# A change to a kernel

A Trainium2 kernel in Tile for eight cores. Each change is traced through the code before it is run; then its result is given, and at the end why.

## The inputs

From the reference program:

~~~python
kernel_name = 'mk_recurrent_d1_jaxref_r8_1de646'
_drawn_inputs = setup_float32
def setup_float32(seed: int=0):
    np.random.seed(seed)
    _w = jnp.asarray
    def _L0_attn_setup():
        import jax, jax.numpy as jnp
        import numpy as np
        import math
        B, S, D, H = (4, 256, 128, 16)
        DK = D // H
        key = jax.random.key(0)
        ks = jax.random.split(key, 5)
        scale = 1.0 / math.sqrt(D)
        return {'x': jax.random.normal(ks[0], (B, S, D), dtype=jnp.float32), 'Wv': jax.random.normal(ks[1], (D, D), dtype=jnp.float32) * scale, 'bv': jax.random.normal(ks[2], (D,), dtype=jnp.float32) * scale, 'Wo': jax.random.normal(ks[3], (D, D), dtype=jnp.float32) * scale, 'bo': jax.random.normal(ks[4], (D,), dtype=jnp.float32) * scale}
    _L0_attn_in = _L0_attn_setup()
    def _L0_ffn_setup():
        import jax, jax.numpy as jnp
        import numpy as np
        E = 8
        TOP_K = 2
        LN_EPS = 1e-05
        def _layernorm(x, g, b):
            mu = jnp.mean(x, axis=-1, keepdims=True)
            var = jnp.var(x, axis=-1, keepdims=True)
            return (x - mu) * jax.lax.rsqrt(var + LN_EPS) * g + b
        key = jax.random.key(0)
        ks = jax.random.split(key, 4)
        B, T, H, HF = (4, 256, 128, 256)
        s_in = 1.0 / np.sqrt(H)
        s_hid = 1.0 / np.sqrt(HF)
        return {'x': jax.random.normal(ks[0], (B, T, H), dtype=jnp.float32), 'ln_g': jnp.ones((H,), dtype=jnp.float32), 'ln_b': jnp.zeros((H,), dtype=jnp.float32), 'rW': jax.random.normal(ks[1], (H, E), dtype=jnp.float32) * s_in, 'rb': jnp.zeros((E,), dtype=jnp.float32), 'W1': jax.random.normal(ks[2], (E, H, HF), dtype=jnp.float32) * s_in, 'b1': jnp.zeros((E, HF), dtype=jnp.float32), 'W2': jax.random.normal(ks[3], (E, HF, H), dtype=jnp.float32) * s_hid, 'b2': jnp.zeros((E, H), dtype=jnp.float32)}
    _L0_ffn_in = _L0_ffn_setup()
    _d = {'L0_attn_x': _L0_attn_in['x'], 'L0_attn_Wv': _L0_attn_in['Wv'], 'L0_attn_bv': _L0_attn_in['bv'], 'L0_attn_Wo': _L0_attn_in['Wo'], 'L0_attn_bo': _L0_attn_in['bo'], 'L0_ffn_ln_g': _L0_ffn_in['ln_g'], 'L0_ffn_ln_b': _L0_ffn_in['ln_b'], 'L0_ffn_rW': _L0_ffn_in['rW'], 'L0_ffn_rb': _L0_ffn_in['rb'], 'L0_ffn_W1': _L0_ffn_in['W1'], 'L0_ffn_b1': _L0_ffn_in['b1'], 'L0_ffn_W2': _L0_ffn_in['W2'], 'L0_ffn_b2': _L0_ffn_in['b2']}
    _x0 = _d['L0_attn_x']
    _d['L0_attn_x'] = jax.random.normal(jax.random.fold_in(jax.random.key(0), 1), (4, 1024, 128), dtype=_x0.dtype)
    del _x0
    return _d
def setup_float32(seed=0):
    import zlib
    import numpy as np
    out = dict(_drawn_inputs(seed))
    spreads = {'L0_ffn_ln_g': (1.0, 0.2),
     'L0_ffn_ln_b': (0.0, 0.1),
     'L0_ffn_rb': (0.0, 0.1),
     'L0_ffn_b1': (0.0, 0.292),
     'L0_ffn_b2': (0.0, 0.1)}
    factors = {}
    for name, (base, spread) in spreads.items():
        noise = np.random.default_rng([zlib.crc32(name.encode()), seed]).standard_normal(out[name].shape)
        drawn = base * np.exp(spread * noise) if base else spread * noise
        out[name] = jnp.asarray(drawn.astype(out[name].dtype))
    for name, factor in factors.items():
        out[name] = (out[name] * factor).astype(out[name].dtype)
    return out
def setup_inputs():
    return {k: jnp.asarray(v).astype(jnp.bfloat16) for k, v in setup_float32(0).items()}
~~~

## The kernel

This version passes the check below.

~~~python
import contextlib
import math
import concourse.bass as bass
from concourse import masks, mybir
from concourse.libnrt import (
    PhysicalAddress,
    get_dma_mask_from_physical,
    logical_to_physical_core_id,
)
from concourse.kernels.custom_comms.operand import DstId, remote_transfer
BF = mybir.dt.bfloat16
F32 = mybir.dt.float32
U32 = mybir.dt.uint32
AF = mybir.ActivationFunctionType
ALU = mybir.AluOpType
AX = mybir.AxisListType
ENG = mybir.EngineType
NODE = 128
EPS = 1e-5
SCALE = 1.0 / math.sqrt(8.0)
SHIFT = 40.0
SAFE = 110.0
_LO = [[(0, 0, 4)], [(1, 1, 3), (3, 3, 1)]]
_HI = [[(0, 4, 4)], [(1, 4, 4)], [(2, 4, 4)], [(3, 4, 4)]]
_MID = [[(2, 2, 2), (6, 6, 2)]]
_END = [[(4, 4, 4)], [(5, 5, 3), (7, 7, 1)]]
ORDER = [_LO + _MID + _HI + _END, _HI + _END + _MID + _LO]
NSTEP = 9
SLOTS = [(1, 0), (2, 0), (3, 0), (4, 0), (5, 0), (6, 0), (7, 0), (5, 1), (6, 1), (7, 1)]
NROWS = [1, 4, 4, 4, 4, 4, 4, 1, 4, 4]
def input_shard_spec():
    return {
        "L0_attn_x": (("core_a", "core_b"), None, None),
        "L0_attn_Wv": ("hbm", None),
        "L0_attn_bv": ("hbm",),
    }
def _phys(logical, parity):
    return logical_to_physical_core_id(logical, parity, trn_type="TRN2")
def _same_map():
    return all(_phys(c, 0) == _phys(c, 1) for c in range(NODE))
def _mask(ps, pd, n, taken=0):
    free = get_dma_mask_from_physical(ps, pd) & ~taken
    mine = [e for e in range(16) if free >> e & 1][:n]
    assert len(mine) == n
    return sum(1 << e for e in mine)
def _send(arm, rank, src, dst, sem, n, taken=0):
    lg = arm.logical % NODE
    pd = _phys(lg - lg % 8 + rank, arm.node_id_4 & 1)
    mask = _mask(arm.pa.phys, pd, n, taken)
    pa = PhysicalAddress.from_phys(pd)
    return (
        remote_transfer(
            dst_ids=[DstId(rid=pa.rid, pnc=pa.pnc)],
            dma_engine_mask=mask,
            remote_sem=sem,
            src=src,
            dst=dst,
        ),
        mask,
    )
def kernel(tc, ins, outs):
    nc = tc.nc
    out = outs[0]
    arms_n = NODE if _same_map() else 4 * NODE
    x = ins["L0_attn_x"]
    W1, W2 = ins["L0_ffn_W1"], ins["L0_ffn_W2"]
    Wo = ins["L0_attn_Wo"]
    with (
        tc.sbuf_pool(name="sb", bufs=1) as sb,
        tc.sbuf_pool(name="eb", bufs=16) as eb,
        tc.sbuf_pool(name="hb", bufs=6) as hbp,
        tc.psum_pool(name="ps", bufs=3) as ps,
        tc.psum_pool(name="pa", bufs=1) as pacc,
        tc.manual_schedule(engines={ENG.PE, ENG.Activation, ENG.DVE, ENG.Pool, ENG.SP}),
    ):
        V, G, A, P = nc.vector, nc.gpsimd, nc.scalar, nc.tensor
        def S(dtype=F32):
            return ps.tile([128, 1024 if dtype == F32 else 2048], dtype, tag="S", name="S")
        def bankA(shape, dtype=F32):
            return pacc.tile(shape, dtype, tag="A", name="bA")
        def bankB(shape, dtype=F32):
            return pacc.tile(shape, dtype, tag="B", name="bB")
        x_sb = sb.tile([128, 8, 128], BF, name="x_sb")
        for g, eng in ((0, nc.sync), (1, A)):
            eng.dma_start(
                out=x_sb[:, 4 * g : 4 * g + 4, :],
                in_=x[0, 512 * g : 512 * g + 512, :].rearrange("(p t) d -> p t d", t=4),
            )
        wv_sb = sb.tile([64, 128], BF, name="wv_sb")
        nc.sync.dma_start(out=wv_sb[:], in_=ins["L0_attn_Wv"][:, :])
        epsb = sb.tile([128, 1], F32, name="epsb")
        rows = sb.tile([32, 128], BF, name="rows")
        V.memset(rows[:], 0.0)
        V.memset(epsb[:], EPS)
        warm = sb.tile([128, 1], F32, name="warm")
        bv = ins["L0_attn_bv"]
        for q in range(2):
            A.dma_start(
                out=rows[q : q + 1, :].rearrange("o (j c) -> o j c", j=4)[:, :, 0:8],
                in_=bv[32 * q : 32 * q + 32].rearrange("(o j k) -> o j k", o=1, j=4),
            )
        A.activation(warm[:], epsb[:], AF.Sqrt)
        nc.sync.dma_start(out=rows[2:18, :], in_=ins["L0_ffn_b1"][:, :].rearrange("e (u f) -> (e u) f", u=2))
        nc.sync.dma_start(out=rows[18:19, :], in_=ins["L0_ffn_ln_g"][:].rearrange("(o d) -> o d", o=1))
        nc.sync.dma_start(out=rows[19:20, :], in_=ins["L0_ffn_ln_b"][:].rearrange("(o d) -> o d", o=1))
        bvb = sb.tile([128, 64], BF, name="bvb")
        nc.sync.dma_start(out=bvb[:], in_=bv[:].partition_broadcast(128))
        wo_sb = sb.tile([128, 128], BF, name="wo_sb")
        rw_sb = sb.tile([128, 8], BF, name="rw_sb")
        rbb = sb.tile([128, 8], BF, name="rbb")
        bob = sb.tile([128, 128], BF, name="bob")
        b2_sb = sb.tile([8, 128], BF, name="b2_sb")
        w1_sb = sb.tile([128, 8, 256], BF, name="w1_sb")
        w2_sb = sb.tile([128, 8, 2, 128], BF, name="w2_sb")
        nc.sync.dma_start(out=rw_sb[:], in_=ins["L0_ffn_rW"][:, :])
        nc.sync.dma_start(out=rbb[:], in_=ins["L0_ffn_rb"][:].partition_broadcast(128))
        nc.sync.dma_start(out=wo_sb[:], in_=Wo[:, :])
        nc.sync.dma_start(out=bob[:], in_=ins["L0_attn_bo"][:].partition_broadcast(128))
        nc.sync.dma_start(out=b2_sb[:], in_=ins["L0_ffn_b2"][:, :])
        ident = sb.tile([128, 128], BF, name="ident")
        masks.make_identity(nc, ident[:])
        wvp = sb.tile([128, 2, 4, 32], BF, name="wvp")
        V.memset(wvp[:], 0.0)
        zero = sb.tile([128, 512], BF, name="zero")
        V.memset(zero[:], 0.0)
        eps2 = sb.tile([128, 1], F32, name="eps2")
        V.memset(eps2[:], EPS * EPS)
        vaug = sb.tile([128, 8, 8, 9], BF, name="vaug")
        V.memset(vaug[:], 1.0)
        pid = G.partition_id()
        own0 = (pid % 2) * 4
        vbd_t = sb.tile([128, 28 * 4 * 72], BF, name="vbd")
        G.memset(vbd_t[:].bitcast(U32), 0)
        vbd = vbd_t[:].rearrange("p (a b j h k) -> p a b j h k", a=4, b=4, h=8, k=9)
        identf = sb.tile([128, 128], F32, name="identf")
        Ts, Tp = [], []
        for pr in range(4):
            T_t = sb.tile([128, 2 * 40 * 128], BF, name=f"T{pr}")
            Ts.append(T_t[:].rearrange("p (h s n e) -> p h s e n", h=2, n=128, e=2))
            Tp.append(T_t[:].bitcast(U32).rearrange("p (h s i c) -> p h s i c", h=2, i=4, c=32))
        def clear(pr):
            for s0 in (2, 16):
                G.memset(Tp[pr][:, :, s0 : s0 + 4, 2:4, :], 0)
        st = sb.tile([128, 8, 6], F32, name="st")
        mv = sb.tile([128, 8, 2], F32, name="mv")
        sd = sb.tile([128, 8, 2], F32, name="sd")
        mr = sb.tile([128, 8, 2], F32, name="mr")
        xn = sb.tile([128, 8, 128], BF, name="xn")
        xT = sb.tile([128, 1024], BF, name="xT")
        cols = sb.tile([128, 32], F32, name="cols")
        wvT = sb.tile([128, 64], BF, name="wvT")
        def bn(lo, hi):
            for i in range(lo, hi):
                V.bn_stats(st[:, i, :], x_sb[:, i, :])
        def aggr(lo, hi):
            for i in range(lo, hi):
                V.bn_aggr(mv[:, i, :], st[:, i, :])
            A.activation(sd[:, lo:hi, 0:1], mv[:, lo:hi, 1:2], AF.Sqrt, bias=epsb[:])
            A.activation(sd[:, lo:hi, 1:2], mv[:, lo:hi, 1:2], AF.Sqrt, scale=1.0 + EPS, bias=eps2[:])
        def norm(eng, i):
            eng.tensor_scalar(
                xn[:, i, :], x_sb[:, i, :], mv[:, i, 0:1], mr[:, i, 0:1], op0=ALU.subtract, op1=ALU.mult
            )
        pt = S(BF)
        pw = bankB([128, 96], BF)
        P.transpose(pw[:, 0:64], wv_sb[:], ident[0:64, 0:64])
        A.copy(wvp[:, :, :, 0:8], pw[:, 0:64].rearrange("p (q j k) -> p q j k", q=2, j=4))
        bn(0, 4)
        aggr(0, 4)
        A.copy(wvT[:], pw[:, 0:64])
        P.transpose(pw[:, 64:96], rows[:], ident[0:32, 0:32])
        A.copy(cols[:], pw[:, 64:96])
        bn(4, 8)
        V.reciprocal(mr[:, 0:4, 0:1], sd[:, 0:4, 0:1])
        aggr(4, 8)
        A.activation(warm[:], sd[:, 7, 0:1], AF.Exp, scale=0.0)
        for i, eng in enumerate((V, V, V, G)):
            norm(eng, i)
        for i in range(4):
            P.transpose(pt[:, 128 * i : 128 * i + 128], xn[:, i, :], ident[:])
        V.tensor_copy(xT[:, 0:512], pt[:, 0:512])
        V.reciprocal(mr[:, 4:8, 0:1], sd[:, 4:8, 0:1])
        V.reciprocal(mr[:, :, 1:2], sd[:, :, 1:2])
        norm(V, 4)
        norm(V, 5)
        pTa = sb.tile([128, 2048], BF, name="pTa")
        pT = [pTa[:, 0:1024], pTa[:, 1024:2048]]
        def proj(dst, q, c):
            P.matmul(
                dst,
                lhsT=wvp[:, q, :, :].rearrange("p j k -> p (j k)"),
                rhs=xT[:, 512 * c : 512 * c + 512],
                start=True,
                stop=True,
            )
        pp = bankA([128, 512])
        proj(pp[:], 0, 0)
        A.activation(pT[0][:, 0:512], pp[:], AF.Identity, bias=cols[:, 0:1])
        norm(V, 6)
        norm(V, 7)
        def second_half():
            ptB = bankB([128, 512], BF)
            for i in range(4):
                P.transpose(ptB[:, 128 * i : 128 * i + 128], xn[:, 4 + i, :], ident[:])
            V.tensor_copy(xT[:, 512:1024], ptB[:])
        def project_b(q, c, t):
            proj(t[:], q, c)
            V.tensor_scalar(
                pT[q][:, 512 * c : 512 * c + 512], t[:], cols[:, q : q + 1], None, op0=ALU.add
            )
        x_own = sb.tile([128, 4, 128], BF, name="x_own")
        mro = sb.tile([128, 4, 3], F32, name="mro")
        xno = sb.tile([128, 4, 128], F32, name="xno")
        zh = sb.tile([128, 4, 128], F32, name="zh")
        xnh = sb.tile([128, 4, 128], BF, name="xnh")
        zT = sb.tile([128, 512], F32, name="zT")
        zTb = sb.tile([128, 512], BF, name="zTb")
        zlo = sb.tile([128, 512], BF, name="zlo")
        wT = sb.tile([8, 512], BF, name="wT")
        wdr = nc.dram_tensor("wdr", [8, 512], BF)
        wb = sb.tile([128, 8, 512], BF, name="wb")
        woT = sb.tile([128, 128], BF, name="woT")
        fin = [sb.tile([128, 8, 256], BF, name=f"fin{c}") for c in range(2)]
        o_tok = sb.tile([128, 8, 8, 8], BF, name="o_tok")
        oT = sb.tile([128, 8, 2, 32], BF, name="oT")
        R = {}
        Es = {}
        def scores(n):
            q, s = divmod(n, NSTEP)
            tiles = [S(), S()]
            for j in range(4):
                o = 512 * (j % 2)
                for i, j0, w in ORDER[q][s]:
                    P.matmul(
                        tiles[j // 2][:, o : o + 128 * w],
                        lhsT=pT[q][32 * j : 32 * j + 32, 128 * i : 128 * i + 128],
                        rhs=pT[q][32 * j : 32 * j + 32, 128 * j0 : 128 * (j0 + w)],
                        start=True,
                        stop=True,
                        tile_position=(32 * j, 0),
                    )
                    o += 128 * w
            return tiles
        def exps(n, tiles):
            q, s = divmod(n, NSTEP)
            for pr in range(2):
                E = eb.tile([128, 1024], BF, tag="E", name="E")
                Es[n, pr] = E
                A.activation(E[:], tiles[pr][:], AF.Exp, scale=SCALE, bias=-SHIFT)
        def flips(n):
            q, s = divmod(n, NSTEP)
            for pr in range(2):
                E = Es[n, pr][:].bitcast(U32).rearrange("p (h n c) -> p h n c", h=2, c=32)
                o = 0
                for i, j0, w in ORDER[q][s]:
                    skip = 1 if j0 == i else 0
                    if w > skip:
                        slot = SLOTS.index((j0 + skip, i // 4))
                        V.transpose(
                            Tp[2 * q + pr][:, :, 2 * slot : 2 * (slot + w - skip), i % 4, :],
                            E[:, :, 2 * (o + skip) : 2 * (o + w), :],
                        )
                    o += w
        acc = {}
        def open_a(q, half):
            acc[q, half] = bankA([128, 512])
            P.matmul(acc[q, half][:], lhsT=ident[:], rhs=zero[:], start=True, stop=False, skip_group_check=True)
        def open_b(q):
            t = acc[q, "B"] = bankB([128, 4, 8, 9])
            P.matmul(
                t[:].rearrange("p a b c -> p (a b c)"), lhsT=ident[:], rhs=zero[:, 0:288],
                start=True, stop=False, skip_group_check=True,
            )
        def av(n, half):
            q, s = divmod(n, NSTEP)
            o = 0
            for i, j0, w in ORDER[q][s]:
                if j0 // 4 == half:
                    c = 128 * (j0 % 4)
                    for hq in range(4):
                        P.matmul(
                            acc[q, half][32 * hq : 32 * hq + 9, c : c + 128 * w],
                            lhsT=vaug[:, i, 4 * q + hq, :],
                            rhs=Es[n, hq // 2][:, 512 * (hq % 2) + o : 512 * (hq % 2) + o + 128 * w],
                            start=False,
                            stop=False,
                            tile_position=(0, 32 * hq),
                            skip_group_check=True,
                        )
                o += 128 * w
        def low(q, slot, heads=range(4)):
            j, gi = SLOTS[slot]
            nr = NROWS[slot]
            accB = acc[q, "B"][:].rearrange("p h (g a) k -> p h g a k", g=2)
            for hq in heads:
                for b in range(4):
                    P.matmul(
                        accB[0 : 32 * nr, hq, gi, :, :],
                        lhsT=Ts[2 * q + hq // 2][:, hq % 2, 2 * slot + b // 2, b % 2, 0 : 32 * nr],
                        rhs=vbd[:, :, b, j - 1, 4 * q + hq, :],
                        start=False,
                        stop=False,
                        skip_group_check=True,
                    )
        aT = [sb.tile([128, 512], BF, name=f"aT{c}") for c in range(2)]
        bsb = sb.tile([128, 4, 2, 4, 9], BF, name="bsb")
        def spill_a(q, half):
            V.tensor_copy(aT[half][:], acc[q, half][:])
        def spill_b(q):
            V.tensor_copy(bsb[:].rearrange("p a g h k -> p h g a k"), acc[q, "B"][:].rearrange("p h (g a) k -> p h g a k", g=2))
        def merge(q):
            accC = acc[q, "C"] = bankA([128, 4, 8, 9])
            P.matmul(
                accC[:].rearrange("p a b c -> p (a b c)"), lhsT=ident[:], rhs=zero[:, 0:288],
                start=True, stop=False, skip_group_check=True,
            )
            for i in range(8):
                P.matmul(
                    accC[:, :, i, :],
                    lhsT=aT[i // 4][:, 128 * (i % 4) : 128 * (i % 4) + 128],
                    rhs=ident[:].rearrange("p (h k) -> p h k", h=4)[:, :, 0:9],
                    start=False,
                    stop=False,
                    skip_group_check=True,
                )
            accg = accC[:].rearrange("p h (g i) k -> p g i h k", g=2)
            for gi in range(2):
                for i in range(4):
                    for a in range(4):
                        P.matmul(
                            accg[32 * a : 32 * a + 32, gi, i, :, :],
                            lhsT=ident[:, 32 * i : 32 * i + 32],
                            rhs=bsb[:, a, gi, :, :],
                            start=False,
                            stop=False,
                            tile_position=(0, 32 * a),
                            skip_group_check=True,
                        )
        def normalise(q):
            src = acc[q, "C"]
            rec = sb.tile([128, 4, 8, 1], F32, name=f"rec{q}")
            V.reciprocal(rec[:], src[:, :, :, 8:9])
            V.tensor_tensor(
                o_tok[:, 4 * q : 4 * q + 4, :, :],
                src[:, :, :, 0:8],
                rec[:].to_broadcast([128, 4, 8, 8]),
                op=ALU.mult,
            )
        def turn():
            po = R["po"] = bankA([64, 8, 128], BF)
            for h in range(8):
                P.transpose(po[:, h, :], o_tok[:, h, :, :].rearrange("p i k -> p (i k)"), ident[:])
        def turned(g):
            for m in range(4):
                V.tensor_copy(
                    oT[32 * m : 32 * m + 32, :, g, :],
                    R["po"][32 * g : 32 * g + 32, :, :].rearrange("k h (x m) -> k h m x", m=4)[:, :, m, :],
                )
        def b48(ap):
            return ap.to_broadcast([128, 4, 8])
        def own_norm():
            G.tensor_copy(mro[:, :, 0:1], mv[:, bass.ds(own0, 4), 0:1])
            G.tensor_copy(mro[:, :, 1:3], mr[:, bass.ds(own0, 4), :])
            G.tensor_copy(x_own[:], x_sb[:, bass.ds(own0, 4), :])
            for t in range(4):
                G.tensor_scalar(
                    zh[:, t, :], x_own[:, t, :], mro[:, t, 0:1], mro[:, t, 2:3], op0=ALU.subtract, op1=ALU.mult
                )
        def own_rest():
            for t in range(4):
                G.tensor_scalar(
                    xno[:, t, :], x_own[:, t, :], mro[:, t, 0:1], mro[:, t, 1:2], op0=ALU.subtract, op1=ALU.mult
                )
            G.tensor_copy(xnh[:], xno[:])
        def late_loads():
            nc.sync.dma_start(out=w1_sb[:], in_=W1[:, :, :].rearrange("e d f -> d e f"))
            nc.sync.dma_start(out=w2_sb[:], in_=W2[:, :, :].rearrange("e (u f) h -> f e u h", u=2))
        vdr = nc.dram_tensor("vdr", [128, 504], BF)
        def spread_v():
            nc.sync.dma_start(out=vdr[:, :], in_=vaug[:, 1:8, :, :].rearrange("p j h k -> p (j h k)"))
            for a in range(4):
                nc.sync.dma_start(
                    out=vbd_t[32 * a : 32 * a + 32, 2016 * a : 2016 * a + 2016].rearrange(
                        "m (u n) -> m u n", u=2
                    ),
                    in_=vdr[:, :].rearrange("(u m e) n -> m u (e n)", u=2, e=2),
                )
        def route_z():
            pz = bankB([128, 512])
            for t in range(4):
                P.transpose(pz[:, 128 * t : 128 * t + 128], zh[:, t, :], identf[:])
            V.tensor_scalar(zT[:], pz[:], cols[:, 18:19], cols[:, 19:20], op0=ALU.mult, op1=ALU.add)
            G.tensor_copy(zTb[:], zT[:])
            G.tensor_tensor(zlo[:], zT[:], zTb[:], op=ALU.subtract)
        def route_logits():
            pl = bankB([128, 4, 8])
            for t in range(4):
                c = slice(128 * t, 128 * t + 128)
                P.matmul(pl[:, t, :], lhsT=zTb[:, c], rhs=rw_sb[:], start=True, stop=False)
                P.matmul(pl[:, t, :], lhsT=zlo[:, c], rhs=rw_sb[:], start=False, stop=True)
            lg = R["lg"] = sb.tile([128, 4, 8], F32, name="lg")
            V.tensor_tensor(
                lg[:], pl[:], b48(rbb[:].rearrange("p (o e) -> p o e", o=1)), op=ALU.add
            )
            m = R["m"] = sb.tile([128, 4, 1], F32, name="m")
            V.tensor_reduce(m[:], lg[:], axis=AX.X, op=ALU.max)
            V.tensor_tensor(lg[:], lg[:], b48(m[:]), op=ALU.subtract)
        sq = xno[:].rearrange("p t (n k) -> p (t n) k", k=8)
        over = sb.tile([128, 1], BF, name="over")
        flag = sb.tile([1, 1], mybir.dt.int32, name="flag")
        def check_rows():
            vv = vaug[:, :, :, 0:8].rearrange("p i h k -> p (i h) k")
            G.tensor_tensor(sq, vv, vv, op=ALU.mult)
            for w in (4, 2, 1):
                G.tensor_tensor(sq[:, :, 0:w], sq[:, :, 0:w], sq[:, :, w : 2 * w], op=ALU.add)
        def check_max():
            top = sb.tile([128, 1], F32, name="top")
            V.tensor_reduce(top[:], sq[:, :, 0:1].rearrange("p n o -> p (n o)"), axis=AX.X, op=ALU.max)
            V.tensor_scalar(over[:], top[:], SAFE / SCALE, None, op0=ALU.is_gt)
        def check_flag():
            pf = bankA([1, 1])
            P.matmul(pf[:], lhsT=over[:], rhs=vaug[:, 0, 0, 8:9], start=True, stop=True)
            V.tensor_copy(flag[:], pf[:])
        def route_exp():
            ex = R["ex"] = sb.tile([128, 4, 8], F32, name="ex")
            A.activation(ex[:], R["lg"][:], AF.Exp)
        def route_prob():
            sm = sb.tile([128, 4, 1], F32, name="sm")
            V.tensor_reduce(sm[:], R["ex"][:], axis=AX.X, op=ALU.add)
            V.reciprocal(sm[:], sm[:])
            pr = R["pr"] = sb.tile([128, 4, 8], F32, name="pr")
            G.tensor_tensor(pr[:], R["ex"][:], b48(sm[:]), op=ALU.mult)
        tri = sb.tile([128, 8, 8], F32, name="tri")
        def route_tri():
            G.memset(tri[:], 1.0)
            G.affine_select(
                out=tri[:], in_=tri[:], pattern=[[1, 8], [-1, 8]], compare_op=ALU.is_gt, fill=0.0,
                base=0, channel_multiplier=0,
            )
        def route_cmp():
            pr = R["pr"]
            gt = R["gt"] = sb.tile([128, 4, 8, 8], F32, name="gt")
            eq = sb.tile([128, 4, 8, 8], F32, name="eq")
            mine = pr[:].rearrange("p t (e o) -> p t e o", o=1).to_broadcast([128, 4, 8, 8])
            other = pr[:].rearrange("p t (o e) -> p t o e", o=1).to_broadcast([128, 4, 8, 8])
            V.tensor_tensor(gt[:], other, mine, op=ALU.is_gt)
            V.tensor_tensor(eq[:], other, mine, op=ALU.is_equal)
            G.tensor_tensor(
                eq[:], eq[:],
                tri[:].rearrange("p (o e) f -> p o e f", o=1).to_broadcast([128, 4, 8, 8]), op=ALU.mult,
            )
            G.tensor_tensor(gt[:], gt[:], eq[:], op=ALU.add)
        def route_top():
            rank = sb.tile([128, 4, 8], F32, name="rank")
            V.tensor_reduce(rank[:], R["gt"][:], axis=AX.X, op=ALU.add)
            msk = R["msk"] = sb.tile([128, 4, 8], F32, name="msk")
            V.scalar_tensor_tensor(msk[:], rank[:], 1.5, R["pr"][:], op0=ALU.is_lt, op1=ALU.mult)
            dn = sb.tile([128, 4, 1], F32, name="dn")
            V.tensor_reduce(dn[:], msk[:], axis=AX.X, op=ALU.add)
            V.tensor_scalar(dn[:], dn[:], 1e-8, None, op0=ALU.max)
            V.reciprocal(dn[:], dn[:])
            wtok = R["wtok"] = sb.tile([128, 4, 8], BF, name="wtok")
            G.tensor_tensor(wtok[:], msk[:], b48(dn[:]), op=ALU.mult)
        def route_spread():
            pwt = bankA([128, 640], BF)
            for t in range(4):
                P.transpose(pwt[0:8, 128 * t : 128 * t + 128], R["wtok"][:, t, :], ident[:])
            P.transpose(pwt[:, 512:640], wo_sb[:], ident[:])
            V.tensor_copy(wT[:], pwt[0:8, 0:512])
            V.tensor_copy(woT[:], pwt[:, 512:640])
            nc.sync.dma_start(out=wdr[:, :], in_=wT[:])
            nc.sync.dma_start(
                out=wb[:].rearrange("p e n -> p (e n)"),
                in_=wdr[:, :].rearrange("e n -> (e n)").partition_broadcast(128),
            )
        def fallback():
            rv = nc.values_load(flag[0:1, 0:1], min_val=0, max_val=128)
            with tc.If(rv > 0):
                with tc.For_i(0, 16, 1) as n:
                    q4 = (n // 8) * 4
                    for j in range(4):
                        half = [bankA([128, 512]), bankB([128, 512])]
                        mx = hbp.tile([128, 2], F32, tag="mx", name="mx")
                        E = eb.tile([128, 2, 512], BF, tag="E", name="E")
                        row = slice(32 * j, 32 * j + 8)
                        qr = hbp.tile([8, 128], BF, tag="qr", name="qr", bufs=1)
                        ky = eb.tile([8, 1024], BF, tag="E", name="ky")
                        V.tensor_copy(qr[:], pTa[row, bass.ds(n * 128, 128)])
                        V.tensor_copy(ky[:], pTa[row, bass.ds((n // 8) * 1024, 1024)])
                        for c in range(2):
                            P.matmul(
                                half[c][:],
                                lhsT=qr[:],
                                rhs=ky[:, 512 * c : 512 * c + 512],
                                start=True,
                                stop=True,
                            )
                            V.tensor_reduce(mx[:, c : c + 1], half[c][:], axis=AX.X, op=ALU.max)
                        V.tensor_tensor(mx[:, 0:1], mx[:, 0:1], mx[:, 1:2], op=ALU.max)
                        V.tensor_scalar(mx[:, 0:1], mx[:, 0:1], -SCALE, None, op0=ALU.mult)
                        for c in range(2):
                            A.activation(E[:, c, :], half[c][:], AF.Exp, scale=SCALE, bias=mx[:, 0:1])
                        pe = bankA([128, 8, 128], BF)
                        for k in range(8):
                            P.transpose(pe[:, k, :], E[:, k // 4, 128 * (k % 4) : 128 * (k % 4) + 128], ident[:])
                        ET = eb.tile([128, 8, 128], BF, tag="E", name="ET")
                        V.tensor_copy(ET[:], pe[:])
                        oa = bankB([128, 9])
                        for k in range(8):
                            P.matmul(
                                oa[:],
                                lhsT=ET[:, k, :],
                                rhs=vaug[:, k, bass.ds(q4 + j, 1), :].rearrange("p o k -> p (o k)"),
                                start=(k == 0),
                                stop=(k == 7),
                            )
                        V.reciprocal(mx[:, 1:2], oa[:, 8:9])
                        V.tensor_scalar(
                            o_tok[:].rearrange("p h i k -> p (h i) k")[:, bass.ds((q4 + j) * 8 + n % 8, 1), :],
                            oa[:, 0:8].rearrange("p (o k) -> p o k", o=1),
                            mx[:, 1:2],
                            None,
                            op0=ALU.mult,
                        )
        with contextlib.ExitStack() as stack:
            lows = {0: [], 1: []}
            def run_lows(q, k):
                for _ in range(min(k, len(lows[q]))):
                    slot, hq = lows[q].pop(0)
                    low(q, slot, [hq])
            def add_lows(q, *slots):
                lows[q] += [(s, h) for s in slots for h in range(4)]
            def step(n, early=None, mid=None):
                t = scores(n)
                exps(n, t)
                if early:
                    early()
                flips(n)
            t = scores(0)
            exps(0, t)
            own_norm()
            second_half()
            G.tensor_copy(identf[:], ident[:])
            for pr in range(4):
                clear(pr)
            t = scores(1)
            exps(1, t)
            project_b(0, 1, bankA([128, 512]))
            pv = bankB([128, 8, 8, 8])
            for i in range(8):
                P.matmul(
                    pv[:, i, :, :], lhsT=xT[:, 128 * i : 128 * i + 128], rhs=wvT[:], start=True, stop=True
                )
            V.tensor_tensor(
                vaug[:, :, :, 0:8],
                pv[:],
                bvb[:].rearrange("p (o h k) -> p o h k", o=1, h=8).to_broadcast([128, 8, 8, 8]),
                op=ALU.add,
            )
            flips(0)
            spread_v()
            late_loads()
            t = scores(2)
            exps(2, t)
            project_b(1, 0, bankA([128, 512]))
            route_z()
            flips(1)
            t = scores(3)
            exps(3, t)
            project_b(1, 1, bankA([128, 512]))
            flips(2)
            check_rows()
            t = scores(4)
            exps(4, t)
            open_a(0, 0)
            av(0, 0)
            av(1, 0)
            av(2, 0)
            route_logits()
            flips(3)
            spill_a(0, 0)
            route_tri()
            t = scores(5)
            exps(5, t)
            route_exp()
            open_b(0)
            open_a(0, 1)
            av(2, 1)
            av(3, 1)
            flips(4)
            route_prob()
            t = scores(6)
            exps(6, t)
            flips(5)
            route_cmp()
            av(4, 1)
            add_lows(0, 0, 1, 2)
            run_lows(0, 8)
            t = scores(7)
            exps(7, t)
            flips(6)
            route_top()
            av(5, 1)
            add_lows(0, 3, 4, 5, 6)
            run_lows(0, 8)
            t = scores(8)
            exps(8, t)
            check_max()
            flips(7)
            av(6, 1)
            run_lows(0, 8)
            own_rest()
            t = scores(9)
            exps(9, t)
            flips(8)
            av(7, 1)
            add_lows(0, 7)
            run_lows(0, 8)
            t = scores(10)
            exps(10, t)
            av(8, 1)
            spill_a(0, 1)
            flips(9)
            add_lows(0, 8, 9)
            run_lows(0, 40)
            t = scores(11)
            exps(11, t)
            spill_b(0)
            flips(10)
            check_flag()
            route_spread()
            for c in range(2):
                G.memset(fin[c][:].rearrange("p r n -> p (r n)").bitcast(U32), 0)
            cc = stack.enter_context(
                tc.collective(replica_groups=[list(range(8))], shared_outs=[fin[0][:], fin[1][:]], sems=2)
            )
            t = scores(12)
            exps(12, t)
            merge(0)
            normalise(0)
            flips(11)
            open_b(1)
            t = scores(13)
            exps(13, t)
            flips(12)
            open_a(1, 1)
            av(9, 1)
            av(10, 1)
            av(11, 1)
            add_lows(1, 3, 4, 5, 6)
            run_lows(1, 4)
            t = scores(14)
            exps(14, t)
            flips(13)
            av(12, 1)
            run_lows(1, 8)
            t = scores(15)
            exps(15, t)
            flips(14)
            av(13, 1)
            add_lows(1, 7)
            run_lows(1, 8)
            t = scores(16)
            exps(16, t)
            flips(15)
            av(14, 1)
            add_lows(1, 8)
            run_lows(1, 4)
            t = scores(17)
            exps(17, t)
            av(15, 1)
            spill_a(1, 1)
            flips(16)
            def project():
                sp = bankA([128, 4, 128])
                oTf = oT[:].rearrange("k h g x -> k (h g x)").rearrange("k (p t) -> k t p", t=4)
                for t in range(4):
                    P.matmul(sp[:, t, :], lhsT=oTf[:, t, :], rhs=woT[:], start=True, stop=True)
                s_sb = sb.tile([128, 4, 128], BF, name="s_sb")
                V.tensor_tensor(
                    s_sb[:], sp[:],
                    bob[:].rearrange("p (o d) -> p o d", o=1).to_broadcast([128, 4, 128]), op=ALU.add,
                )
                return s_sb
            W1o, mixt = {}, {}
            def up(e):
                ph = W1o[e] = S()
                for u in range(2):
                    P.matmul(
                        ph[:, 512 * u : 512 * u + 512],
                        lhsT=w1_sb[:, e, 128 * u : 128 * u + 128],
                        rhs=zTb[:],
                        start=True,
                        stop=True,
                    )
            hws = {}
            def act(e):
                for u in range(2):
                    k = 2 * e + u
                    hid = hbp.tile([128, 512], BF, tag="hid", name="hid")
                    hw = hbp.tile([128, 512], BF, tag="hw", name="hw")
                    A.activation(
                        hid[:], W1o[e][:, 512 * u : 512 * u + 512], AF.Gelu, bias=cols[:, 2 + k : 3 + k]
                    )
                    eng = G if k in (5, 9) else V
                    eng.tensor_tensor(hw[:], hid[:], wb[:, e, :], op=ALU.mult)
                    hws[e, u] = hw
            def down(e):
                for u in range(2):
                    for t in range(4):
                        P.matmul(
                            mixt["m"][:, t, :],
                            lhsT=hws[e, u][:, 128 * t : 128 * t + 128],
                            rhs=w2_sb[:, e, u, :],
                            start=False,
                            stop=False,
                            skip_group_check=True,
                        )
            up(0)
            add_lows(1, 9)
            run_lows(1, 40)
            open_a(1, 0)
            av(15, 0)
            av(16, 0)
            up(1)
            add_lows(1, 0)
            run_lows(1, 40)
            av(17, 0)
            flips(17)
            spill_a(1, 0)
            up(2)
            add_lows(1, 1, 2)
            run_lows(1, 40)
            spill_b(1)
            merge(1)
            normalise(1)
            fallback()
            act(0)
            mix = mixt["m"] = bankB([128, 4, 128])
            P.matmul(
                mix[:].rearrange("p t d -> p (t d)"), lhsT=ident[:],
                rhs=xnh[:].rearrange("p t d -> p (t d)"),
                start=True, stop=False, skip_group_check=True,
            )
            for t in range(4):
                P.matmul(
                    mix[:, t, :], lhsT=wT[:, 128 * t : 128 * t + 128], rhs=b2_sb[:],
                    start=False, stop=False, skip_group_check=True,
                )
            turn()
            up(3)
            act(1)
            turned(0)
            down(0)
            up(4)
            act(2)
            turned(1)
            down(1)
            up(5)
            act(3)
            s_sb = project()
            down(2)
            for e in range(4, 8):
                if e + 2 < 8:
                    up(e + 2)
                act(e)
                down(e - 1)
            down(7)
            gate = sb.tile([128, 4, 128], BF, name="gate")
            res = sb.tile([128, 4, 128], BF, name="res")
            hs = [slice(0, 2), slice(2, 4)]
            for h in hs:
                A.activation(gate[:, h, :], mix[:, h, :], AF.Silu)
                V.tensor_tensor(gate[:, h, :], gate[:, h, :], s_sb[:, h, :], op=ALU.mult)
                V.tensor_tensor(res[:, h, :], gate[:, h, :], x_own[:, h, :], op=ALU.add)
            def gathered(c):
                nc.sync.dma_start(
                    out=out[:, :, :].rearrange("b (h p t) d -> p (b h) t d", h=2, t=4)[
                        :, 1:8, 2 * c : 2 * c + 2, :
                    ],
                    in_=fin[c][:].rearrange("p r (t d) -> p r t d", t=2)[:, 1:8, :, :],
                )
            nc.scalar.dma_start(out=out[0, 0:512, :].rearrange("(p t) d -> p t d", t=4), in_=res[:])
            for phase in range(3):
                for arm in tc.SwitchCoreId([ENG.Pool], n=arms_n):
                    rank = arm.logical % 8
                    if phase < 2 and rank > 0:
                        src = res[:, hs[phase], :].rearrange("p t d -> p (t d)")
                        a, _ = _send(arm, 0, src, fin[phase][:, rank, :], cc.sems[phase].sem, 8)
                        cc.remote_dma_fused([a])
                    if phase == 0 and rank == 0:
                        cc.wait_entry_barrier(synchronizes=[fin[0][:], fin[1][:]])
                    if phase > 0 and rank == 0:
                        cc.wait_inc(cc.sems[phase - 1], 56, acquire=[fin[phase - 1][:]])
                if phase > 0:
                    gathered(phase - 1)
~~~

## The check

Each version is built for the chip and then run in the instruction-level simulator with its race detector on. The run must end, and the outputs must be finite and agree with the reference within bounds. A version can fail by a data race, a semaphore race, a deadlock, NaN or inf, wrong values, a read of memory that it has not written, or a refusal by the build. The simulator fills memory that was never written with NaN and refuses most reads of bytes that still belong to an earlier tile. Tile gives a tile its slot at its first write; tiles of one tag take their slots in the order in which the code first writes them, while other ready work may be reordered; a deadlock over slots is found when the kernel is built. The race detector takes semaphore waits and drains, with what follows from them, as order. Queue order serves between TensorE's matmuls and transposes, except in the row-tile case below; on another engine it does not order a compute instruction's write after an earlier compute instruction's read, whatever the distance. It also counts as data races, when nothing orders them, two engines on one PSUM bank and 32-partition quadrant, reads included; two matmuls from different row tiles of one tiling mode into one bank and quadrant; and two Pool instructions in which different Q7 cores both read or both write the same 16 partitions, the cores being counted from each operand's start partition. A wait on an engine's compute instruction covers its earlier compute instructions. Most reads of SBUF or PSUM bytes last written under another tensor's name are refused, padding included.

## Change 1, to the kernel above

~~~diff
--- before.py
+++ after.py
@@ -417,10 +417,6 @@
             top = sb.tile([128, 1], F32, name="top")
             V.tensor_reduce(top[:], sq[:, :, 0:1].rearrange("p n o -> p (n o)"), axis=AX.X, op=ALU.max)
             V.tensor_scalar(over[:], top[:], SAFE / SCALE, None, op0=ALU.is_gt)
-        def check_flag():
-            pf = bankA([1, 1])
-            P.matmul(pf[:], lhsT=over[:], rhs=vaug[:, 0, 0, 8:9], start=True, stop=True)
-            V.tensor_copy(flag[:], pf[:])
         def route_exp():
             ex = R["ex"] = sb.tile([128, 4, 8], F32, name="ex")
             A.activation(ex[:], R["lg"][:], AF.Exp)
@@ -462,7 +458,10 @@
             wtok = R["wtok"] = sb.tile([128, 4, 8], BF, name="wtok")
             G.tensor_tensor(wtok[:], msk[:], b48(dn[:]), op=ALU.mult)
         def route_spread():
-            pwt = bankA([128, 640], BF)
+            pwt = bankA([128, 648], BF)
+            pf = pwt[0:1, 640:642].bitcast(F32)
+            P.matmul(pf, lhsT=over[:], rhs=vaug[:, 0, 0, 8:9], start=True, stop=True)
+            V.tensor_copy(flag[:], pf)
             for t in range(4):
                 P.transpose(pwt[0:8, 128 * t : 128 * t + 128], R["wtok"][:, t, :], ident[:])
             P.transpose(pwt[:, 512:640], wo_sb[:], ident[:])
@@ -479,7 +478,7 @@
                 with tc.For_i(0, 16, 1) as n:
                     q4 = (n // 8) * 4
                     for j in range(4):
-                        half = [bankA([128, 512]), bankB([128, 512])]
+                        sc = S()
                         mx = hbp.tile([128, 2], F32, tag="mx", name="mx")
                         E = eb.tile([128, 2, 512], BF, tag="E", name="E")
                         row = slice(32 * j, 32 * j + 8)
@@ -489,23 +488,23 @@
                         V.tensor_copy(ky[:], pTa[row, bass.ds((n // 8) * 1024, 1024)])
                         for c in range(2):
                             P.matmul(
-                                half[c][:],
+                                sc[:, 512 * c : 512 * c + 512],
                                 lhsT=qr[:],
                                 rhs=ky[:, 512 * c : 512 * c + 512],
                                 start=True,
                                 stop=True,
                             )
-                            V.tensor_reduce(mx[:, c : c + 1], half[c][:], axis=AX.X, op=ALU.max)
-                        V.tensor_tensor(mx[:, 0:1], mx[:, 0:1], mx[:, 1:2], op=ALU.max)
+                        V.tensor_reduce(mx[:, 0:1], sc[:], axis=AX.X, op=ALU.max)
                         V.tensor_scalar(mx[:, 0:1], mx[:, 0:1], -SCALE, None, op0=ALU.mult)
-                        for c in range(2):
-                            A.activation(E[:, c, :], half[c][:], AF.Exp, scale=SCALE, bias=mx[:, 0:1])
+                        A.activation(
+                            E[:].rearrange("p c n -> p (c n)"), sc[:], AF.Exp, scale=SCALE, bias=mx[:, 0:1]
+                        )
                         pe = bankA([128, 8, 128], BF)
                         for k in range(8):
                             P.transpose(pe[:, k, :], E[:, k // 4, 128 * (k % 4) : 128 * (k % 4) + 128], ident[:])
                         ET = eb.tile([128, 8, 128], BF, tag="E", name="ET")
                         V.tensor_copy(ET[:], pe[:])
-                        oa = bankB([128, 9])
+                        oa = bankA([128, 9])
                         for k in range(8):
                             P.matmul(
                                 oa[:],
@@ -576,46 +575,46 @@
             av(0, 0)
             av(1, 0)
             av(2, 0)
+            spill_a(0, 0)
             route_logits()
             flips(3)
-            spill_a(0, 0)
             route_tri()
             t = scores(5)
             exps(5, t)
             route_exp()
             open_b(0)
-            open_a(0, 1)
-            av(2, 1)
-            av(3, 1)
             flips(4)
             route_prob()
             t = scores(6)
             exps(6, t)
             flips(5)
             route_cmp()
+            open_a(0, 1)
+            av(2, 1)
+            av(3, 1)
             av(4, 1)
             add_lows(0, 0, 1, 2)
-            run_lows(0, 8)
+            run_lows(0, 5)
             t = scores(7)
             exps(7, t)
             flips(6)
             route_top()
             av(5, 1)
             add_lows(0, 3, 4, 5, 6)
-            run_lows(0, 8)
+            run_lows(0, 9)
             t = scores(8)
             exps(8, t)
             check_max()
             flips(7)
             av(6, 1)
-            run_lows(0, 8)
+            run_lows(0, 10)
             own_rest()
             t = scores(9)
             exps(9, t)
             flips(8)
             av(7, 1)
             add_lows(0, 7)
-            run_lows(0, 8)
+            run_lows(0, 40)
             t = scores(10)
             exps(10, t)
             av(8, 1)
@@ -627,8 +626,7 @@
             exps(11, t)
             spill_b(0)
             flips(10)
-            check_flag()
-            route_spread()
+            merge(0)
             for c in range(2):
                 G.memset(fin[c][:].rearrange("p r n -> p (r n)").bitcast(U32), 0)
             cc = stack.enter_context(
@@ -636,10 +634,10 @@
             )
             t = scores(12)
             exps(12, t)
-            merge(0)
             normalise(0)
             flips(11)
             open_b(1)
+            route_spread()
             t = scores(13)
             exps(13, t)
             flips(12)
@@ -648,7 +646,6 @@
             av(10, 1)
             av(11, 1)
             add_lows(1, 3, 4, 5, 6)
-            run_lows(1, 4)
             t = scores(14)
             exps(14, t)
             flips(13)
@@ -665,7 +662,7 @@
             flips(15)
             av(14, 1)
             add_lows(1, 8)
-            run_lows(1, 4)
+            run_lows(1, 40)
             t = scores(17)
             exps(17, t)
             av(15, 1)
@@ -716,26 +713,24 @@
                             stop=False,
                             skip_group_check=True,
                         )
-            up(0)
             add_lows(1, 9)
             run_lows(1, 40)
+            up(0)
             open_a(1, 0)
             av(15, 0)
             av(16, 0)
-            up(1)
             add_lows(1, 0)
             run_lows(1, 40)
             av(17, 0)
             flips(17)
             spill_a(1, 0)
-            up(2)
             add_lows(1, 1, 2)
             run_lows(1, 40)
             spill_b(1)
+            up(1)
             merge(1)
+            up(2)
             normalise(1)
-            fallback()
-            act(0)
             mix = mixt["m"] = bankB([128, 4, 128])
             P.matmul(
                 mix[:].rearrange("p t d -> p (t d)"), lhsT=ident[:],
@@ -747,6 +742,8 @@
                     mix[:, t, :], lhsT=wT[:, 128 * t : 128 * t + 128], rhs=b2_sb[:],
                     start=False, stop=False, skip_group_check=True,
                 )
+            fallback()
+            act(0)
             turn()
             up(3)
             act(1)
~~~

### Trace

1. The hunks, in order.
 - `check_flag` is removed; its matmul and copy go into `route_spread` as `pf = pwt[0:1, 640:642].bitcast(F32)`. `pwt` (tag A) grows from 640 to 648 bf16.
 - `fallback`: the scores go from `bankA`/`bankB` to `sc = S()` (pool `ps`, tag S), with one reduce and one Exp over 1024 columns; `oa` goes from tag B to tag A.
 - Half 0: `spill_a(0, 0)` precedes `route_logits`; `open_a(0, 1)`, `av(2, 1)`, `av(3, 1)` come after `route_cmp`; the low counts become 5, 9, 10, 40.
 - `merge(0)` moves to step 11 and `route_spread` to step 12, after `open_b(1)`.
 - Half 1: `run_lows(1, 4)` at step 13 goes; step 16 runs 40.
 - Tail: `up(0)`, `up(1)`, `up(2)` are respaced; `fallback()` and `act(0)` come after the opening of `mix` (tag B).

2. PSUM space. One S tile is 1024 x 4 = 4096 bytes, two banks; with `bufs=3` that is six banks. Tags A and B take one each, eight in all. `pwt` is 648 x 2 = 1296 bytes, within one bank. The total is unchanged.

3. Is `pf` legal? Column 640 of bf16 is byte 1280, a multiple of 4, and two bf16 make one fp32. The matmul writes fp32 to partition 0, and `V.tensor_copy(flag[:], pf)` reads one PSUM input. The later transposes write columns 0..639, so they miss bytes 1280..1283. Both engines use one bank of one tile, and the bank-level dependency puts the DVE read between the matmul and the transposes. `over` is written by `check_max` at step 8. Nothing is wrong here.

4. Does any tag A tile open before its predecessor is finished? At step 4 `acc[0,0]` is closed by `spill_a(0, 0)`. `acc[0,1]` opens at step 6 and is spilled at step 10. Then come accC by `merge(0)`, read by `normalise(0)`; `pwt`, read by the copies in `route_spread`; and `acc[1,1]` at step 13. Each last reader is printed before the next first write. For tag B, `pl` is read in `route_logits` before `open_b(0)`; `spill_b(0)` comes before `open_b(1)`; `spill_b(1)` comes before `mix`. The order is consistent.

5. Do the moved `av` calls still find their E tiles? Tag E has 16 slots, two per step. `Es[2, *]` are tiles 4 and 5, and by step 6 tiles 12 and 13 have been written, so none has been reused. `Es[2, *]` are reused only by step 10, after `av(2, 1)` in the text. That holds.

6. Low counts, q=0: 12 queued, 5 run, 7 left; plus 20 gives 27, minus 9 gives 18, minus 10 gives 8; plus 4 gives 12, all run at step 9. Slots 3..6 and 7 need flips up to step 8, and `flips(8)` precedes. Slots 8, 9 run at step 10, after `flips(9)`; their sources (i = 4, 5, 6) were flipped by step 8. For q=1: 16, minus 8 is 8, plus 4 minus 8 is 4, plus 4 gives 8, all run at step 16. Slot 8 is fed by i = 4 and 5, steps 13 and 14, already flipped. Slot 9 is queued after step 17. `merge(0)` at step 11 follows `spill_a(0, 1)` and `spill_b(0)`, and its `bsb` is rewritten only by `spill_b(1)`. No read comes before its writer.

7. Fallback operands. `sc[:]` is [128, 1024] fp32 over two banks, the same extent that `exps` gives to the ScalarE; E is flattened to 1024, matching. Each matmul writes 512 columns, one bank. `mx[:, 0:1]` is written by the reduce, then scaled, then used as bias; `mx[:, 1:2]` is written by the reciprocal before use. `pe` in A is read by the `ET` copy before `oa` takes A. `mix` now stays in B over the fallback, and the new body no longer touches B. So the move off tag B is coherent.

8. Where does `sc` get its slot? The S tiles written just before the fallback are, in code order, the two of `scores(17)`, then `ph` of `up(0)`, `up(1)` and `up(2)`. The two of `scores(17)` are released by `exps(17)`. The three `ph` tiles then fill all three slots: `W1o[0]`, `W1o[1]`, `W1o[2]`. Their only readers are in `act(e)`: `A.activation(hid[:], W1o[e][:, 512 * u : 512 * u + 512], AF.Gelu, ...)`. The printed order is `up(1)`, `merge(1)`, `up(2)`, `normalise(1)`, `mix`, `fallback()`, `act(0)`. So at `fallback()` no `ph` tile has been read.

9. Could something free a slot earlier? The first `sc` matmul, at n = 0, j = 0, c = 0, is the fourth live S tile and needs `W1o[0]` released. The release needs both Gelu reads of `act(0)`, u = 0 and u = 1. Those stand after `fallback()` on the ScalarE, and the fallback itself puts an Exp on the ScalarE that reads `sc`. `tc.manual_schedule` names Activation, PE, DVE, Pool and SP, so the written order on each is kept. Also, `with tc.If(rv > 0)` is scheduled as one discrete unit, so `act(0)` cannot slip inside it. Thus `sc` waits for `act(0)`, and `act(0)` waits for the block that holds `sc`.

10. Does the branch being untaken help? With these inputs `flag` may well be 0, but slots are allocated when the kernel is built and the body is traced whatever the flag. In the text before the change the body took only A and B, both free after `normalise(1)`, so holding three `ph` tiles over it did no harm. Now `S()` inside it makes the cycle.

11. Remaining places. `run_lows` before `up(0)` touches only B and SBUF. `up(1)` and `up(2)` need slots 2 and 3, which `exps(17)` freed. `turn()` takes A after `oa` is consumed. No other fault appears.

12. Weighing: the only fault found is the slot cycle on tag S, certain on every schedule that keeps the written ScalarE order, and met at the build before any value is computed. The residual doubt is whether the builder would hoist `act(0)` above the conditional; `manual_schedule` speaks against that. The forecast is a deadlock over the S slots found at build time.

Verdict before the run: it deadlocks (chance of passing: 5 in 100).

### Result

The version deadlocked.

~~~text
concourse.bass_interp.DeadlockException: Deadlock detected!
Tile S_1174 (needed by I-1161, BassTileConditionalBlock from kernel.py::477) is waiting for a slot of tag 'S' (without tag= or offset=, a tile's tag is its name) of pool 'ps' (bufs=3); all of that tag's slots are held by S_1017, S_1090, S_1135.
If the tiles on a line above must be live at the same time, raise bufs= for their tag or give some of them another tag.
Core 0, ins I-1312, InstActivation from kernel.py::699 deadlocked waiting for instruction I-1161, BassTileConditionalBlock from kernel.py::477 to start in instruction I-1312
Core 0, ins I-1313, InstTensorTensor from kernel.py::703 deadlocked waiting for instruction I-1312, InstActivation from kernel.py::699 to complete in instruction I-1313
Core 0, ins I-1313, InstTensorTensor from kernel.py::703 deadlocked waiting for instruction I-1161, BassTileConditionalBlock from kernel.py::477 to start in instruction I-1313
Core 0, ins I-1316, InstActivation from kernel.py::699 deadlocked waiting for instruction I-1312, InstActivation from kernel.py::699 to start in instruction I-1316
Core 0, ins I-1317, InstTensorTensor from kernel.py::703 deadlocked waiting for instruction I-1316, InstActivation from kernel.py::699 to complete in instruction I-1317
Core 0, ins I-1317, InstTensorTensor from kernel.py::703 deadlocked waiting for instruction I-1313, InstTensorTensor from kernel.py::703 to start in instruction I-1317
Core 0, ins I-1319, InstMatmult from kernel.py::352 deadlocked waiting for instruction I-1207, InstTensorScalarPtr from kernel.py::517 to complete in instruction I-1319
Core 0, ins I-1319, InstMatmult from kernel.py::352 deadlocked waiting for instruction I-1300, InstMatmult from kernel.py::509 to start in instruction I-1319
Core 0, ins I-1319, InstMatmult from kernel.py::352 deadlocked waiting for instruction I-1161, BassTileConditionalBlock from kernel.py::477 to start in instruction I-1319
Core 0, ins I-1320, InstMatmult from kernels/tile_own_c
~~~

## Trying a fix

Steps 8 and 9 found it: `S_1174` is `sc` in the conditional I-1161; holders `S_1017`, `S_1090`, `S_1135` are `up(0)`, `up(1)`, `up(2)`; I-1312 is `act(0)`'s first Gelu, waiting for the block. One slot must stay free; moving `up(2)` behind `fallback()` supplies it.

~~~diff
--- before.py
+++ after.py
@@ -730,5 +730,4 @@
             up(1)
             merge(1)
-            up(2)
             normalise(1)
             mix = mixt["m"] = bankB([128, 4, 128])
@@ -744,4 +743,5 @@
                 )
             fallback()
+            up(2)
             act(0)
             turn()
~~~

Only `W1o[0]` and `W1o[1]` stay live over the block, so `sc` has the third slot, and each j's Exp frees it for the next j. After the block `up(2)` takes it and `up(3)` waits for `act(0)`, printed before it. PSUM stays at eight banks, and the fallback no longer touches B, where `mix` is open. The main remaining risk is the fp32 view `pf` inside the bf16 `pwt`, or another fault that the failed build hid. Chance of passing: 87 in 100.

The patched version deadlocked.

~~~text
concourse.bass_interp.DeadlockException: Deadlock detected!
Tile S_1171 (needed by I-1158, BassTileConditionalBlock from kernel.py::477) is waiting for a slot of tag 'S' (without tag= or offset=, a tile's tag is its name) of pool 'ps' (bufs=3); only 2 of that tag's slots are held (by S_1017, S_1090), but this control-flow block can't start until as many are free as its body uses.
If the tiles on a line above must be live at the same time, raise bufs= for their tag or give some of them another tag.
Core 0, ins I-1308, InstMatmult from kernel.py::686 deadlocked waiting for instruction I-1280, InstMatmult from kernel.py::490 to start in instruction I-1308
Core 0, ins I-1308, InstMatmult from kernel.py::686 deadlocked waiting for instruction I-1158, BassTileConditionalBlock from kernel.py::477 to start in instruction I-1308
[cut]
~~~

### A second try, on top of the first

The first try named the right fault, but its patch fell short. With `up(2)` moved, only `S_1017` and `S_1090`, the tiles of `up(0)` and `up(1)`, are held, yet I-1158, the conditional, still cannot start for `S_1171`: the block needs as many free slots as its body uses, and one is too few. The body calls `S()` once for each of four j, so it likely spreads them over two or three slots, although each Exp ends one `sc`. I-1308 at line 686 is an `up(2)` matmul waiting behind the block; the message is cut after it. The two held tiles are read only by `act(0)` and `act(1)`, after `fallback()`. The block can use at most all three slots, so no `ph` tile may be live over it: `up(0)` and `up(1)` go behind it too.

~~~diff
--- before.py
+++ after.py
@@ -716,5 +716,4 @@
             add_lows(1, 9)
             run_lows(1, 40)
-            up(0)
             open_a(1, 0)
             av(15, 0)
@@ -728,5 +727,4 @@
             run_lows(1, 40)
             spill_b(1)
-            up(1)
             merge(1)
             normalise(1)
@@ -743,4 +741,6 @@
                 )
             fallback()
+            up(0)
+            up(1)
             up(2)
             act(0)
~~~

Before the block the last S tiles are those of `scores(17)`, freed by `exps(17)`, so all three slots are free whatever the body takes. Afterwards `up(0)` to `up(2)` fill them, and `up(3)` waits for `act(0)`, printed earlier. Tag A is free after `normalise(1)`, and the body leaves B to `mix`. The moved matmuls read only `w1_sb` and `zTb`, never rewritten. A fault at `pf` or in the reordered `merge(0)`, hidden until now, is the remaining risk. Chance of passing: 89 in 100.

The patched version passed the check.

The run confirms that the block starts when no `ph` tile is live over it, and `pf` and the early `merge(0)` passed too; the patched version was not run on a chip. The patch cures the fault for the check, but gives up issuing `up(0)` to `up(2)` among the tail's lows and `merge(1)`. "so no `ph` tile may be live over it" is not shown: if two free slots suffice, `up(0)` could stay.

## Why change 1 failed

The deciding rule, stated by the second message, is that a control-flow block cannot start until as many slots of a tag are free as its body uses. One free slot was too few for a body with four `S()` calls, and three were enough; two were not run.

The fixed ScalarE order, from `tc.manual_schedule`, keeps the Gelus behind the block. Before the change, the body took no `S` tile, so three held ones did no harm.

On a chip. The build stops while the instructions are being ordered, so no program exists and nothing reaches a chip.

The trace in hindsight. The forecast was right. Steps 8 and 9 decided it, and by the real cause. Step 6 has two false statements. It says "plus 20 gives 27, minus 9 gives 18, minus 10 gives 8; plus 4 gives 12": `add_lows(0, 3, 4, 5, 6)` adds 4 × 4 = 16, so 7 becomes 23, then 14, 4, and 8 run at step 9. It also says "Slots 3..6 and 7 need flips up to step 8": slots 3..6 are fed by steps 3 to 6 and slot 7 by step 7. Step 10's "the body took only A and B" holds for PSUM alone: the body also took the SBUF tags `mx`, `E` and `qr`. None of these touches the verdict. Step 9 looks for one slot, for the first `sc`; the first try's run shows that one free slot does not let the block start. The first result settles step 12's doubt whether `act(0)` could be hoisted above the conditional: I-1312 waits for I-1161 to start. The patched version's pass bears out that the check finds no other fault in the rest of the change. It does not vouch for the values that the new fallback body computes, since the body runs only where `flag` is above 0 and no run shown says that it was.

To carry over. When a change makes a block draw on a pool tag it did not use before, count the tiles of that tag live at the block and check that as many slots are free as its body uses, with the last readers of the others printed before the block on their engine. A body that calls for several tiles in turn can need more than one slot at its start, even if each is finished before the next.
